# A change to a kernel

A Trainium2 kernel in Tile for eight cores. Each change is traced through the code before it is run; then its result is given, and at the end why.

## The inputs

From the reference program:

~~~python
kernel_name = 'mk_adj_ffn_d1_adj_r2_b4e8ac'
~~~

The reference program's inputs, by name, type and shape, before any split over the cores:

~~~text
x: bfloat16 [128, 64, 128]
adj: bfloat16 [128, 64, 64]
L0_gnn_W_rel: bfloat16 [128, 128]
L0_gnn_b_rel: bfloat16 [128]
L0_gnn_W_root: bfloat16 [128, 128]
L0_gnn_ln_gamma: bfloat16 [128]
L0_gnn_ln_beta: bfloat16 [128]
L0_ffn_Wg: bfloat16 [8, 128]
L0_ffn_bg: bfloat16 [8]
L0_ffn_W1: bfloat16 [8, 512, 128]
L0_ffn_b1: bfloat16 [8, 512]
L0_ffn_W2: bfloat16 [8, 128, 512]
L0_ffn_b2: bfloat16 [8, 128]
~~~

## The kernel

This version passes the check below.

~~~python
from contextlib import ExitStack
from concourse import bass, mybir
from concourse.masks import make_identity
FP32 = mybir.dt.float32
BF16 = mybir.dt.bfloat16
ALU = mybir.AluOpType
ACTF = mybir.ActivationFunctionType
AX = mybir.AxisListType
P = 128
NT = 8
G = 4
TPG = 2
GT = TPG * P
E = 8
HC = 4
EPS = 1e-5
def input_shard_spec():
    ax = ("core_a", "core_b", "hbm")
    return {"x": (ax, None, None), "adj": (ax, None, None)}
def kernel(tc, ins, outs):
    nc = tc.nc
    with ExitStack() as ctx:
        ctx.enter_context(tc.manual_schedule())
        const = ctx.enter_context(tc.sbuf_pool(name="const", bufs=1))
        work = ctx.enter_context(tc.sbuf_pool(name="work", bufs=2))
        small = ctx.enter_context(tc.sbuf_pool(name="small", bufs=2))
        hpool = ctx.enter_context(tc.sbuf_pool(name="hpool", bufs=4))
        ps_up = ctx.enter_context(tc.psum_pool(name="ps_up", bufs=2))
        ps_acc = ctx.enter_context(tc.psum_pool(name="ps_acc", bufs=2))
        ps_m = ctx.enter_context(tc.psum_pool(name="ps_m", bufs=2))
        dram = ctx.enter_context(tc.tile_pool(name="dram", bufs=1, space=bass.MemoryType.DRAM))
        x_sb = const.tile([P, NT, P], BF16, name="x_sb")
        gb = const.tile([P, 2], BF16, name="gb")
        wcat = const.tile([P, 2, P], BF16, name="wcat")
        adj_sb = const.tile([P, NT, P], BF16, name="adj_sb")
        w1n = const.tile([P, E, HC, P], BF16, name="w1n")
        w2n = const.tile([P, E, P, HC], BF16, name="w2n")
        b1r = const.tile([E, P, HC], BF16, name="b1r")
        pad = const.tile([P, 4, P], BF16, name="pad")
        wg_sb = const.tile([E, P + 1], BF16, name="wg_sb")
        eps_t = const.tile([P, 2], FP32, name="eps_t")
        gbf = const.tile([P, 2], FP32, name="gbf")
        wgp = const.tile([P, 2, P], BF16, name="wgp")
        wgd = const.tile([E, P], FP32, name="wgd")
        wgT = const.tile([P, 2, E], BF16, name="wgT")
        ident = const.tile([P, P], BF16, name="ident")
        adjT = const.tile([P, NT, P], BF16, name="adjT")
        b1n = const.tile([P, HC, E], BF16, name="b1n")
        wT = const.tile([P, E, 2, HC, P], BF16, name="wT")
        zt_bufs = [const.tile([P, TPG, P], BF16, name=f"zb{k}") for k in range(2)]
        cc_bufs = [const.tile([P, TPG, P], BF16, name=f"cb{k}") for k in range(2)]
        xv = ins["x"][:, :, :].flatten().rearrange("(t p d) -> p t d", p=P, d=P)
        av = ins["adj"][:, :, :].rearrange("(t b) i j -> b i t j", b=2)
        w1v = ins["L0_ffn_W1"][:, :, :].rearrange("e (p c) d -> p e c d", c=HC)
        w2v = ins["L0_ffn_W2"][:, :, :].rearrange("e d (p c) -> d e p c", c=HC)
        make_identity(nc, ident[:])
        nc.vector.memset(adj_sb[:], 0.0)
        nc.vector.memset(pad[:], 0.0)
        nc.vector.memset(pad[0:1, 0, :], 1.0)
        nc.vector.memset(eps_t[:, 0:1], EPS)
        nc.vector.memset(eps_t[:, 1:2], EPS * EPS)
        nc.vector.memset(wgp[:], 0.0)
        for k in range(2):
            nc.vector.memset(zt_bufs[k][:], 1.0)
            nc.vector.memset(cc_bufs[k][:], 0.0)
        nc.sync.dma_start(out=x_sb[:, 0:2, :], in_=xv[:, 0:2, :])
        nc.scalar.dma_start(out=wcat[:, 0, :], in_=ins["L0_gnn_W_rel"][:, :])
        nc.scalar.dma_start(out=wcat[:, 1, :], in_=ins["L0_gnn_W_root"][:, :])
        nc.scalar.preload_act_table_set("natural_log_exp_and_others")
        nc.gpsimd.dma_start(out=gb[:, 0:1], in_=ins["L0_gnn_ln_gamma"][:].unsqueeze(1))
        nc.gpsimd.dma_start(out=gb[:, 1:2], in_=ins["L0_gnn_ln_beta"][:].unsqueeze(1))
        nc.gpsimd.dma_start(out=b1r[:], in_=ins["L0_ffn_b1"][:, :].rearrange("e (p c) -> e p c", c=HC))
        nc.sync.dma_start(out=adj_sb[0:64, :, 0:64], in_=av[0])
        nc.sync.dma_start(out=adj_sb[64:128, :, 64:128], in_=av[1])
        nc.sync.dma_start(out=w1n[:, 0:2], in_=w1v[:, 0:2])
        nc.sync.dma_start(out=w2n[:, 0:2], in_=w2v[:, 0:2])
        nc.sync.dma_start(out=x_sb[:, 2:4, :], in_=xv[:, 2:4, :])
        nc.gpsimd.dma_start(out=pad[0:1, 1, :], in_=ins["L0_gnn_b_rel"][:].unsqueeze(0))
        nc.gpsimd.dma_start(out=wg_sb[:, 0:P], in_=ins["L0_ffn_Wg"][:, :])
        nc.gpsimd.dma_start(out=wg_sb[:, P:P + 1], in_=ins["L0_ffn_bg"][:].unsqueeze(1))
        nc.sync.dma_start(out=w1n[:, 2:4], in_=w1v[:, 2:4])
        nc.sync.dma_start(out=w2n[:, 2:4], in_=w2v[:, 2:4])
        nc.sync.dma_start(out=w1n[:, 4:8], in_=w1v[:, 4:8])
        nc.sync.dma_start(out=w2n[:, 4:8], in_=w2v[:, 4:8])
        nc.sync.dma_start(out=x_sb[:, 4:NT, :], in_=xv[:, 4:NT, :])
        nc.sync.dma_start(out=pad[0:E, 2, :], in_=ins["L0_ffn_b2"][:, :])
        def prep_gate():
            nc.vector.tensor_scalar(out=wgd[:], in0=wg_sb[:, 0:P], scalar1=wg_sb[:, P - 1:P], scalar2=None,
                                    op0=ALU.subtract)
            nc.vector.tensor_copy(wgd[:, P - 1:P], wg_sb[:, P:P + 1])
            nc.vector.tensor_copy(wgp[0:E, 0, :], wgd[:])
            nc.vector.tensor_tensor(out=wgp[0:E, 1, :], in0=wgd[:], in1=wgp[0:E, 0, :], op=ALU.subtract)
            pwg = ps_acc.tile([P, 2, P], BF16, name="acc")
            nc.tensor.transpose(pwg[:, 0, :], wgp[:, 0, :], ident[:])
            nc.tensor.transpose(pwg[:, 1, :], wgp[:, 1, :], ident[:])
            nc.vector.tensor_copy(wgT[:], pwg[:, :, 0:E])
        def prep_adj(q, eng):
            pa = ps_acc.tile([P, 4, P], BF16, name="acc")
            for k in range(4):
                nc.tensor.transpose(pa[:, k, :], adj_sb[:, 4 * q + k, :], ident[:])
            if eng:
                nc.scalar.copy(adjT[:, 4 * q:4 * q + 4, :], pa[:])
            else:
                nc.vector.tensor_copy(adjT[:, 4 * q:4 * q + 4, :], pa[:])
        def prep_b1():
            pb = ps_acc.tile([P, HC, E], BF16, name="acc")
            for c in range(HC):
                nc.tensor.transpose(pb[:, c, :], b1r[:, :, c], ident[0:E, 0:E])
            nc.vector.tensor_copy(b1n[:], pb[:])
        w1p_t = {}
        pw_t = {}
        def prep_sub(e):
            w1p = work.tile([P, HC, P], BF16, name="w1p", bufs=3)
            w1p_t[e] = w1p
            nc.gpsimd.tensor_tensor(out=w1p[:, :, 0:P - 1], in0=w1n[:, e, :, 0:P - 1],
                                    in1=w1n[:, e, :, P - 1:P].to_broadcast([P, HC, P - 1]), op=ALU.subtract)
            nc.gpsimd.tensor_copy(w1p[:, :, P - 1:P], b1n[:, :, e].unsqueeze(2))
        def prep_w2(e):
            pw_t[e] = ps_up.tile([P, 2, HC, P], BF16, name="pup")
            for c in range(HC):
                nc.tensor.transpose(pw_t[e][:, 1, c, :], w2n[:, e, :, c], ident[:])
        def prep_w1(e, eng):
            for c in range(HC):
                nc.tensor.transpose(pw_t[e][:, 0, c, :], w1p_t[e][:, c, :], ident[:])
            if eng == 0:
                nc.vector.tensor_copy(wT[:, e], pw_t[e][:])
            else:
                nc.scalar.copy(wT[:, e], pw_t[e][:])
        def ln_stats(src, tag):
            st = small.tile([P, TPG, 6], FP32, name="st" + tag)
            mv = small.tile([P, TPG, 2], FP32, name="mv" + tag)
            for t in range(TPG):
                nc.vector.bn_stats(out=st[:, t, :], in_=src[:, t, :])
            for t in range(TPG):
                nc.vector.bn_aggr(out=mv[:, t, :], in_=st[:, t, :])
            return mv
        mine = const.tile([P, NT, P], BF16, name="mine")
        every = [const.tile([P, 8, TPG, P], BF16, name=f"every{g}") for g in range(G)]
        def front(g, res):
            early = nc.vector if g == 0 else nc.gpsimd
            xg = x_sb[:, TPG * g:TPG * (g + 1), :]
            mv = ln_stats(xg, "a")
            yield
            lnv = small.tile([P, 2, TPG], FP32, name="lnv")
            rr = small.tile([P, 2, TPG], FP32, name="rr")
            nc.scalar.activation(lnv[:, 1, :], mv[:, :, 1], ACTF.Ln, bias=eps_t[:, 1:2], scale=1.0 + EPS)
            nc.scalar.activation(rr[:, 1, :], lnv[:, 1, :], ACTF.Exp, scale=-0.5)
            nc.scalar.activation(lnv[:, 0, :], mv[:, :, 1], ACTF.Ln, bias=eps_t[:, 0:1], scale=1.0)
            nc.scalar.activation(rr[:, 0, :], lnv[:, 0, :], ACTF.Exp, scale=-0.5)
            yield
            hn = work.tile([P, TPG, P], BF16, name="hn")
            for t in range(TPG):
                nc.vector.tensor_scalar(out=hn[:, t, :], in0=xg[:, t, :], scalar1=mv[:, t, 0:1],
                                        scalar2=rr[:, 1, t:t + 1], op0=ALU.subtract, op1=ALU.mult)
            yield
            pt = ps_m.tile([P, TPG, P], BF16, name="pm")
            for t in range(TPG):
                nc.tensor.transpose(pt[:, t, :], hn[:, t, :], ident[:])
            yield
            hT = work.tile([P, TPG, P], BF16, name="hT")
            if g == 0:
                nc.vector.tensor_scalar(out=hT[:], in0=pt[:], scalar1=gbf[:, 0:1], scalar2=gbf[:, 1:2], op0=ALU.mult, op1=ALU.add)
            else:
                nc.scalar.activation(hT[:], pt[:], ACTF.Identity, bias=gbf[:, 1:2], scale=gbf[:, 0:1])
            ab = small.tile([P, 3, TPG], FP32, name="ab")
            early.tensor_scalar(out=ab[:, 0, :], in0=rr[:, 0, :], scalar1=1.0, scalar2=1.0, op0=ALU.mult, op1=ALU.add)
            early.tensor_tensor(out=ab[:, 1, :], in0=rr[:, 0, :], in1=mv[:, :, 0], op=ALU.mult)
            early.tensor_scalar(out=ab[:, 2, :], in0=ab[:, 1, :], scalar1=-1.0, scalar2=0.0, op0=ALU.mult, op1=ALU.add)
            s = work.tile([P, TPG, P], FP32, name="s")
            for t in range(TPG):
                early.tensor_scalar(out=s[:, t, :], in0=xg[:, t, :], scalar1=ab[:, 0, t:t + 1],
                                    scalar2=ab[:, 2, t:t + 1], op0=ALU.mult, op1=ALU.add)
            yield
            pu = ps_m.tile([P, TPG, P], FP32, name="pm")
            for t in range(TPG):
                nc.tensor.matmul(pu[:, t, :], lhsT=hT[:, t, :], rhs=wcat[:, 0, :], start=(t == 0), stop=(t == TPG - 1))
            pc = ps_m.tile([P, TPG, P], FP32, name="pm")
            for t in range(TPG):
                nc.tensor.matmul(pc[:, t, :], lhsT=hT[:, t, :], rhs=wcat[:, 1, :], start=(t == 0), stop=False)
            for t in range(TPG):
                nc.tensor.matmul(pc[:, t, :], lhsT=pad[:, 0, :], rhs=pad[:, 1, :], start=False, stop=False)
            yield
            u = work.tile([P, TPG, P], BF16, name="u")
            nc.scalar.copy(u[:], pu[:])
            yield
            for t in range(TPG):
                nc.tensor.matmul(pc[:, t, :], lhsT=adjT[:, TPG * g + t, :], rhs=u[:, t, :], start=False, stop=(t == TPG - 1))
            yield
            y = work.tile([P, TPG, P], FP32, name="y", bufs=4)
            nc.vector.scalar_tensor_tensor(out=y[:], in0=pc[:], scalar=0.0, in1=s[:], op0=ALU.max, op1=ALU.add)
            mv2 = ln_stats(y, "b")
            yield
            ln2 = small.tile([P, TPG], FP32, name="ln2")
            nc.scalar.activation(ln2[:], mv2[:, :, 1], ACTF.Ln, bias=eps_t[:, 0:1], scale=1.0)
            r2 = small.tile([P, TPG], FP32, name="r2")
            nc.scalar.activation(r2[:], ln2[:], ACTF.Exp, scale=-0.5)
            yield
            z = zt_bufs[g % 2]
            for t in range(TPG):
                nc.vector.tensor_scalar(out=z[:, t, 0:P - 1], in0=y[:, t, 0:P - 1], scalar1=mv2[:, t, 0:1],
                                        scalar2=r2[:, t:t + 1], op0=ALU.subtract, op1=ALU.mult)
            yield
            pz = ps_m.tile([P, TPG, P], BF16, name="pm")
            for t in range(TPG):
                nc.tensor.transpose(pz[:, t, :], z[:, t, :], ident[:])
            yield
            zT = work.tile([P, GT], BF16, name="zT")
            nc.scalar.copy(zT[:], pz[:].rearrange("p t q -> p (t q)"))
            res["zT"], res["y"] = zT, y
            yield
            pg = ps_m.tile([P, TPG, E], FP32, name="pm")
            for t in range(TPG):
                for k in range(2):
                    nc.tensor.matmul(pg[:, t, :], lhsT=zT[:, t * P:(t + 1) * P], rhs=wgT[:, k, :],
                                     start=(t == 0 and k == 0), stop=(t == TPG - 1 and k == 1))
            yield
            mx = small.tile([P, TPG, 8], FP32, name="mx")
            for t in range(TPG):
                nc.vector.max(out=mx[:, t, :], in_=pg[:, t, :])
            dd = small.tile([P, TPG, E], FP32, name="dd")
            nc.vector.tensor_tensor(out=dd[:], in0=pg[:], in1=mx[:, :, 0:1].to_broadcast([P, TPG, E]), op=ALU.subtract)
            mk = small.tile([P, TPG, E], FP32, name="mk")
            nc.vector.tensor_tensor(out=mk[:], in0=pg[:], in1=mx[:, :, 1:2].to_broadcast([P, TPG, E]), op=ALU.is_ge)
            yield
            ex = small.tile([P, TPG, E], FP32, name="ex")
            nc.scalar.activation(ex[:], dd[:], ACTF.Exp)
            yield
            em = small.tile([P, TPG, E], FP32, name="em")
            nc.vector.tensor_tensor(out=em[:], in0=ex[:], in1=mk[:], op=ALU.mult)
            sm = small.tile([P, TPG], FP32, name="sm")
            nc.vector.reduce_sum(out=sm[:], in_=em[:], axis=AX.X)
            rs = small.tile([P, TPG], FP32, name="rs")
            nc.vector.reciprocal(rs[:], sm[:])
            c = cc_bufs[g % 2]
            if g == 0:
                c32 = small.tile([P, TPG, E], FP32, name="c32")
                nc.vector.tensor_tensor(out=c32[:], in0=em[:], in1=rs[:].unsqueeze(2).to_broadcast([P, TPG, E]), op=ALU.mult)
                nc.vector.tensor_copy(c[:, :, 0:E], c32[:])
                res["c"] = c32
            else:
                nc.vector.tensor_tensor(out=c[:, :, 0:E], in0=em[:], in1=rs[:].unsqueeze(2).to_broadcast([P, TPG, E]), op=ALU.mult)
            yield
            pct = ps_m.tile([P, TPG, P], BF16, name="pm")
            for t in range(TPG):
                nc.tensor.transpose(pct[:, t, :], c[:, t, :], ident[:])
            yield
            cT = work.tile([P, GT], BF16, name="cT")
            nc.vector.tensor_copy(cT[:], pct[:].rearrange("p t q -> p (t q)"))
            res["cT"] = cT
            yield
            if g > 0:
                cd = dram.tile([E, GT], BF16, name=f"cd{g}")
                nc.sync.dma_start(out=cd[:], in_=cT[0:E, :])
                cbc = work.tile([P, E, GT], BF16, name="cbc")
                nc.sync.dma_start(out=cbc[:], in_=cd[:].partition_broadcast(P))
                res["cbc"] = cbc
                yield
        def scale_z(g, k):
            r = res[g]
            if k == 0:
                r["zc"] = work.tile([P, E, GT], BF16, name="zc")
            nc.vector.tensor_tensor(out=r["zc"][:, 2 * k:2 * k + 2, :], in0=r["zT"][:].unsqueeze(1).to_broadcast([P, 2, GT]),
                                    in1=r["cbc"][:, 2 * k:2 * k + 2, :], op=ALU.mult)
        def evac(on_act, pu):
            h = hpool.tile([P, HC, GT], BF16, name="h")
            if on_act:
                nc.scalar.activation(h[:], pu[:], ACTF.Relu)
            else:
                nc.vector.tensor_scalar(out=h[:], in0=pu[:], scalar1=0.0, scalar2=None, op0=ALU.max)
            return h
        def up(e, rhs, on_act):
            pu = ps_up.tile([P, HC, GT], FP32, name="pup")
            for c in range(HC):
                nc.tensor.matmul(pu[:, c, :], lhsT=wT[:, e, 0, c, :], rhs=rhs, start=True, stop=True)
            return evac(on_act, pu)
        def ffn0(r):
            hs = {}
            accs = work.tile([P, TPG, P], FP32, name="accs", bufs=1)
            def down(e):
                pd = ps_acc.tile([P, TPG, P], FP32, name="acc")
                for c in range(HC):
                    for t in range(TPG):
                        nc.tensor.matmul(pd[:, t, :], lhsT=hs[e][:, c, t * P:(t + 1) * P], rhs=wT[:, e, 1, c, :],
                                         start=(c == 0 and t == 0), stop=(c == HC - 1 and t == TPG - 1))
                prev = r["y"] if e == 0 else accs
                for t in range(TPG):
                    nc.vector.scalar_tensor_tensor(out=accs[:, t, :], in0=pd[:, t, :], scalar=r["c"][:, t, e:e + 1],
                                                   in1=prev[:, t, :], op0=ALU.mult, op1=ALU.add)
            for e in range(E):
                hs[e] = up(e, r["zT"][:], e in (0, 1, 3, 4, 6, 7))
                yield
                if e >= 2:
                    down(e - 2)
                    yield
            down(E - 2)
            yield
            down(E - 1)
            pb = ps_acc.tile([P, TPG, P], FP32, name="acc")
            for t in range(TPG):
                nc.tensor.matmul(pb[:, t, :], lhsT=r["cT"][:, t * P:(t + 1) * P], rhs=pad[:, 2, :], start=(t == 0), stop=(t == TPG - 1))
            nc.vector.tensor_tensor(out=mine[:, 0:TPG, :], in0=pb[:], in1=accs[:], op=ALU.add)
            yield
        def ffn(g, r):
            acc = ps_acc.tile([P, TPG, P], FP32, name="acc")
            zc = r["zc"]
            hs = {}
            def down(e, t):
                for c in range(HC):
                    nc.tensor.matmul(acc[:, t, :], lhsT=hs[e][:, c, t * P:(t + 1) * P], rhs=wT[:, e, 1, c, :],
                                     start=False, stop=(e == E - 1 and c == HC - 1 and t == TPG - 1))
            def fin(t0, t1):
                o = mine[:, TPG * g + t0:TPG * g + t1, :]
                nc.vector.tensor_tensor(out=o, in0=acc[:, t0:t1, :], in1=r["y"][:, t0:t1, :], op=ALU.add)
            for e in range(E):
                hs[e] = up(e, zc[:, e, :], e % 2 == 0)
                if e == 1:
                    for t in range(TPG):
                        nc.tensor.matmul(acc[:, t, :], lhsT=r["cT"][:, t * P:(t + 1) * P], rhs=pad[:, 2, :], start=(t == 0), stop=False)
                yield
                if e >= 2:
                    for t in range(TPG):
                        down(e - 2, t)
                    yield
            for e in (E - 2, E - 1):
                for t in range(TPG):
                    down(e, t)
                yield
            fin(0, TPG)
            yield
        def step(gen, n=1):
            for _ in range(n):
                if next(gen, "end") == "end":
                    return False
            return True
        res = [{} for _ in range(G)]
        f = [front(g, res[g]) for g in range(G)]
        step(f[0], 2)
        step(f[1], 1)
        nc.gpsimd.tensor_copy(gbf[:], gb[:])
        step(f[0], 1)
        step(f[1], 1)
        step(f[0], 1)
        prep_adj(0, 1)
        prep_b1()
        prep_sub(0)
        step(f[0], 1)
        step(f[1], 1)
        prep_w2(0)
        step(f[0], 1)
        step(f[1], 1)
        step(f[0], 1)
        prep_w2(1)
        step(f[1], 1)
        step(f[0], 1)
        prep_sub(1)
        prep_w1(0, 1)
        step(f[0], 1)
        step(f[1], 1)
        step(f[0], 1)
        step(f[1], 1)
        prep_gate()
        prep_w1(1, 1)
        step(f[0], 1)
        step(f[1], 1)
        prep_sub(2)
        prep_sub(3)
        step(f[0], 1)
        step(f[1], 1)
        step(f[0], 1)
        step(f[1], 1)
        step(f[0], 1)
        prep_w2(2)
        prep_w1(2, 0)
        step(f[0], 1)
        step(f[1], 1)
        step(f[0], 1)
        step(f[1], 1)
        prep_adj(1, 1)
        step(f[0], 1)
        step(f[1], 1)
        for e in range(4, E):
            prep_sub(e)
        ov = outs[0][:, :, :].flatten().rearrange("(r t p d) -> p r t d", r=8, t=NT, p=P)
        with tc.collective(replica_groups=[list(range(8))], shared_outs=[ev[:] for ev in every], sems=G) as cc:
            inc = [0] * G
            def send(g):
                inc[g] = cc.remote_dma_broadcast_einops(every[g][:], mine[:, TPG * g:TPG * (g + 1), :],
                                                        remote_sem=cc.sems[g], repeat="R p t d -> S p R t d")
            def store(g):
                cc.wait_inc(cc.sems[g], inc[g], acquire=[every[g][:]])
                for t in range(TPG):
                    eng = nc.scalar if (g == G - 1 and t == 1) else nc.sync
                    eng.dma_start(out=ov[:, :, TPG * g + t, :], in_=every[g][:, :, t, :])
            k = 0
            fg = ffn0(res[0])
            while step(fg):
                step(f[1] if k < 8 else f[2])
                if k == 3:
                    step(f[0], 2)
                if k in (0, 2, 4, 6, 8):
                    e = 3 + k // 2
                    prep_w2(e)
                    prep_w1(e, e % 2)
                k += 1
            step(f[1], 100)
            for g in range(1, G):
                for k in range(4):
                    scale_z(g, k)
                fg = ffn(g, res[g])
                k = 0
                while step(fg):
                    if g < 3:
                        if not step(f[2]):
                            step(f[3])
                    k += 1
                    if k == 2:
                        send(g - 1)
                    if k == 10:
                        store(g - 1)
                if g + 1 < G:
                    step(f[g + 1], 100)
            send(G - 1)
            store(G - 1)
~~~

## The check

Each version is built for the chip and then run in the instruction-level simulator with its race detector on. The run must end, and the outputs must be finite and agree with the reference within bounds. A version can fail by a data race, a semaphore race, a deadlock, NaN or inf, wrong values, a read of memory that it has not written, or a refusal by the build. The simulator fills memory that was never written with NaN and refuses most reads of bytes that still belong to an earlier tile. Tile gives a tile its slot at its first write; tiles of one tag take their slots in the order in which the code first writes them, while other ready work may be reordered; a deadlock over slots is found when the kernel is built.

## Change 1, to the kernel above

~~~diff
--- before.py
+++ after.py
@@ -24,7 +24,7 @@
         const = ctx.enter_context(tc.sbuf_pool(name="const", bufs=1))
         work = ctx.enter_context(tc.sbuf_pool(name="work", bufs=2))
         small = ctx.enter_context(tc.sbuf_pool(name="small", bufs=2))
-        hpool = ctx.enter_context(tc.sbuf_pool(name="hpool", bufs=4))
+        hpool = ctx.enter_context(tc.sbuf_pool(name="hpool", bufs=9))
         ps_up = ctx.enter_context(tc.psum_pool(name="ps_up", bufs=2))
         ps_acc = ctx.enter_context(tc.psum_pool(name="ps_acc", bufs=2))
         ps_m = ctx.enter_context(tc.psum_pool(name="ps_m", bufs=2))
@@ -47,39 +47,40 @@
         adjT = const.tile([P, NT, P], BF16, name="adjT")
         b1n = const.tile([P, HC, E], BF16, name="b1n")
         wT = const.tile([P, E, 2, HC, P], BF16, name="wT")
-        zt_bufs = [const.tile([P, TPG, P], BF16, name=f"zb{k}") for k in range(2)]
-        cc_bufs = [const.tile([P, TPG, P], BF16, name=f"cb{k}") for k in range(2)]
+        zt_bufs = [const.tile([P, 2 + 2 * (k == 2), P], BF16, name=f"zb{k}") for k in range(3)]
+        cc_bufs = [const.tile([P, 2 + 2 * (k == 2), P], BF16, name=f"cb{k}") for k in range(3)]
         xv = ins["x"][:, :, :].flatten().rearrange("(t p d) -> p t d", p=P, d=P)
         av = ins["adj"][:, :, :].rearrange("(t b) i j -> b i t j", b=2)
         w1v = ins["L0_ffn_W1"][:, :, :].rearrange("e (p c) d -> p e c d", c=HC)
         w2v = ins["L0_ffn_W2"][:, :, :].rearrange("e d (p c) -> d e p c", c=HC)
-        make_identity(nc, ident[:])
+        nc.sync.dma_start(out=x_sb[:, 0:2, :], in_=xv[:, 0:2, :])
+        nc.scalar.dma_start(out=x_sb[:, 2:4, :], in_=xv[:, 2:4, :])
+        nc.gpsimd.dma_start(out=wcat[:, 0, :], in_=ins["L0_gnn_W_rel"][:, :])
         nc.vector.memset(adj_sb[:], 0.0)
         nc.vector.memset(pad[:], 0.0)
         nc.vector.memset(pad[0:1, 0, :], 1.0)
         nc.vector.memset(eps_t[:, 0:1], EPS)
         nc.vector.memset(eps_t[:, 1:2], EPS * EPS)
         nc.vector.memset(wgp[:], 0.0)
-        for k in range(2):
+        for k in range(3):
             nc.vector.memset(zt_bufs[k][:], 1.0)
             nc.vector.memset(cc_bufs[k][:], 0.0)
-        nc.sync.dma_start(out=x_sb[:, 0:2, :], in_=xv[:, 0:2, :])
-        nc.scalar.dma_start(out=wcat[:, 0, :], in_=ins["L0_gnn_W_rel"][:, :])
-        nc.scalar.dma_start(out=wcat[:, 1, :], in_=ins["L0_gnn_W_root"][:, :])
+        nc.scalar.dma_start(out=w1n[:, 0:2], in_=w1v[:, 0:2])
         nc.scalar.preload_act_table_set("natural_log_exp_and_others")
+        nc.sync.dma_start(out=adj_sb[0:64, :, 0:64], in_=av[0])
+        nc.sync.dma_start(out=adj_sb[64:128, :, 64:128], in_=av[1])
+        make_identity(nc, ident[:])
         nc.gpsimd.dma_start(out=gb[:, 0:1], in_=ins["L0_gnn_ln_gamma"][:].unsqueeze(1))
         nc.gpsimd.dma_start(out=gb[:, 1:2], in_=ins["L0_gnn_ln_beta"][:].unsqueeze(1))
-        nc.gpsimd.dma_start(out=b1r[:], in_=ins["L0_ffn_b1"][:, :].rearrange("e (p c) -> e p c", c=HC))
-        nc.sync.dma_start(out=adj_sb[0:64, :, 0:64], in_=av[0])
-        nc.sync.dma_start(out=adj_sb[64:128, :, 64:128], in_=av[1])
-        nc.sync.dma_start(out=w1n[:, 0:2], in_=w1v[:, 0:2])
+        nc.gpsimd.dma_start(out=wcat[:, 1, :], in_=ins["L0_gnn_W_root"][:, :])
+        nc.gpsimd.tensor_copy(gbf[:], gb[:])
         nc.sync.dma_start(out=w2n[:, 0:2], in_=w2v[:, 0:2])
-        nc.sync.dma_start(out=x_sb[:, 2:4, :], in_=xv[:, 2:4, :])
-        nc.gpsimd.dma_start(out=pad[0:1, 1, :], in_=ins["L0_gnn_b_rel"][:].unsqueeze(0))
-        nc.gpsimd.dma_start(out=wg_sb[:, 0:P], in_=ins["L0_ffn_Wg"][:, :])
-        nc.gpsimd.dma_start(out=wg_sb[:, P:P + 1], in_=ins["L0_ffn_bg"][:].unsqueeze(1))
+        nc.sync.dma_start(out=b1r[:], in_=ins["L0_ffn_b1"][:, :].rearrange("e (p c) -> e p c", c=HC))
         nc.sync.dma_start(out=w1n[:, 2:4], in_=w1v[:, 2:4])
         nc.sync.dma_start(out=w2n[:, 2:4], in_=w2v[:, 2:4])
+        nc.sync.dma_start(out=pad[0:1, 1, :], in_=ins["L0_gnn_b_rel"][:].unsqueeze(0))
+        nc.sync.dma_start(out=wg_sb[:, 0:P], in_=ins["L0_ffn_Wg"][:, :])
+        nc.sync.dma_start(out=wg_sb[:, P:P + 1], in_=ins["L0_ffn_bg"][:].unsqueeze(1))
         nc.sync.dma_start(out=w1n[:, 4:8], in_=w1v[:, 4:8])
         nc.sync.dma_start(out=w2n[:, 4:8], in_=w2v[:, 4:8])
         nc.sync.dma_start(out=x_sb[:, 4:NT, :], in_=xv[:, 4:NT, :])
@@ -109,12 +110,12 @@
             nc.vector.tensor_copy(b1n[:], pb[:])
         w1p_t = {}
         pw_t = {}
-        def prep_sub(e):
+        def prep_sub(e, eng):
             w1p = work.tile([P, HC, P], BF16, name="w1p", bufs=3)
             w1p_t[e] = w1p
-            nc.gpsimd.tensor_tensor(out=w1p[:, :, 0:P - 1], in0=w1n[:, e, :, 0:P - 1],
+            eng.tensor_tensor(out=w1p[:, :, 0:P - 1], in0=w1n[:, e, :, 0:P - 1],
                                     in1=w1n[:, e, :, P - 1:P].to_broadcast([P, HC, P - 1]), op=ALU.subtract)
-            nc.gpsimd.tensor_copy(w1p[:, :, P - 1:P], b1n[:, :, e].unsqueeze(2))
+            eng.tensor_copy(w1p[:, :, P - 1:P], b1n[:, :, e].unsqueeze(2))
         def prep_w2(e):
             pw_t[e] = ps_up.tile([P, 2, HC, P], BF16, name="pup")
             for c in range(HC):
@@ -126,140 +127,161 @@
                 nc.vector.tensor_copy(wT[:, e], pw_t[e][:])
             else:
                 nc.scalar.copy(wT[:, e], pw_t[e][:])
-        def ln_stats(src, tag):
-            st = small.tile([P, TPG, 6], FP32, name="st" + tag)
-            mv = small.tile([P, TPG, 2], FP32, name="mv" + tag)
-            for t in range(TPG):
+        def ln_stats(src, n, tag):
+            st = small.tile([P, n, 6], FP32, name="st" + tag)
+            mv = small.tile([P, n, 2], FP32, name="mv" + tag)
+            for t in range(n):
                 nc.vector.bn_stats(out=st[:, t, :], in_=src[:, t, :])
-            for t in range(TPG):
+            for t in range(n):
                 nc.vector.bn_aggr(out=mv[:, t, :], in_=st[:, t, :])
             return mv
         mine = const.tile([P, NT, P], BF16, name="mine")
-        every = [const.tile([P, 8, TPG, P], BF16, name=f"every{g}") for g in range(G)]
-        def front(g, res):
-            early = nc.vector if g == 0 else nc.gpsimd
-            xg = x_sb[:, TPG * g:TPG * (g + 1), :]
-            mv = ln_stats(xg, "a")
-            yield
-            lnv = small.tile([P, 2, TPG], FP32, name="lnv")
-            rr = small.tile([P, 2, TPG], FP32, name="rr")
+        every = [const.tile([P, 8, 2 if g < 3 else 1, P], BF16, name=f"every{g}") for g in range(G + 1)]
+        def front(k, t0, n, res):
+            sfx = str(n)
+            early = nc.vector if k == 0 else nc.gpsimd
+            xg = x_sb[:, t0:t0 + n, :]
+            mv = ln_stats(xg, n, "a" + sfx)
+            yield
+            lnv = small.tile([P, 2, n], FP32, name="lnv" + sfx)
+            rr = small.tile([P, 2, n], FP32, name="rr" + sfx)
             nc.scalar.activation(lnv[:, 1, :], mv[:, :, 1], ACTF.Ln, bias=eps_t[:, 1:2], scale=1.0 + EPS)
             nc.scalar.activation(rr[:, 1, :], lnv[:, 1, :], ACTF.Exp, scale=-0.5)
             nc.scalar.activation(lnv[:, 0, :], mv[:, :, 1], ACTF.Ln, bias=eps_t[:, 0:1], scale=1.0)
             nc.scalar.activation(rr[:, 0, :], lnv[:, 0, :], ACTF.Exp, scale=-0.5)
             yield
-            hn = work.tile([P, TPG, P], BF16, name="hn")
-            for t in range(TPG):
-                nc.vector.tensor_scalar(out=hn[:, t, :], in0=xg[:, t, :], scalar1=mv[:, t, 0:1],
-                                        scalar2=rr[:, 1, t:t + 1], op0=ALU.subtract, op1=ALU.mult)
-            yield
-            pt = ps_m.tile([P, TPG, P], BF16, name="pm")
-            for t in range(TPG):
+            hn = work.tile([P, n, P], BF16, name="hn" + sfx)
+            if k == 2:
+                hb = small.tile([P, 2, n], FP32, name="hb" + sfx)
+                nc.gpsimd.tensor_tensor(out=hb[:, 0, :], in0=rr[:, 1, :], in1=mv[:, :, 0], op=ALU.mult)
+                nc.gpsimd.tensor_scalar(out=hb[:, 1, :], in0=hb[:, 0, :], scalar1=-1.0, scalar2=0.0, op0=ALU.mult, op1=ALU.add)
+            for t in range(n):
+                if k == 2:
+                    nc.gpsimd.tensor_scalar(out=hn[:, t, :], in0=xg[:, t, :], scalar1=rr[:, 1, t:t + 1],
+                                            scalar2=hb[:, 1, t:t + 1], op0=ALU.mult, op1=ALU.add)
+                else:
+                    nc.vector.tensor_scalar(out=hn[:, t, :], in0=xg[:, t, :], scalar1=mv[:, t, 0:1],
+                                            scalar2=rr[:, 1, t:t + 1], op0=ALU.subtract, op1=ALU.mult)
+            yield
+            pt = ps_m.tile([P, n, P], BF16, name="pm")
+            for t in range(n):
                 nc.tensor.transpose(pt[:, t, :], hn[:, t, :], ident[:])
             yield
-            hT = work.tile([P, TPG, P], BF16, name="hT")
-            if g == 0:
+            hT = work.tile([P, n, P], BF16, name="hT" + sfx)
+            if k == 0:
                 nc.vector.tensor_scalar(out=hT[:], in0=pt[:], scalar1=gbf[:, 0:1], scalar2=gbf[:, 1:2], op0=ALU.mult, op1=ALU.add)
             else:
                 nc.scalar.activation(hT[:], pt[:], ACTF.Identity, bias=gbf[:, 1:2], scale=gbf[:, 0:1])
-            ab = small.tile([P, 3, TPG], FP32, name="ab")
+            ab = small.tile([P, 3, n], FP32, name="ab" + sfx)
             early.tensor_scalar(out=ab[:, 0, :], in0=rr[:, 0, :], scalar1=1.0, scalar2=1.0, op0=ALU.mult, op1=ALU.add)
             early.tensor_tensor(out=ab[:, 1, :], in0=rr[:, 0, :], in1=mv[:, :, 0], op=ALU.mult)
             early.tensor_scalar(out=ab[:, 2, :], in0=ab[:, 1, :], scalar1=-1.0, scalar2=0.0, op0=ALU.mult, op1=ALU.add)
-            s = work.tile([P, TPG, P], FP32, name="s")
-            for t in range(TPG):
+            s = work.tile([P, n, P], FP32, name="s" + sfx)
+            for t in range(n):
                 early.tensor_scalar(out=s[:, t, :], in0=xg[:, t, :], scalar1=ab[:, 0, t:t + 1],
                                     scalar2=ab[:, 2, t:t + 1], op0=ALU.mult, op1=ALU.add)
             yield
-            pu = ps_m.tile([P, TPG, P], FP32, name="pm")
-            for t in range(TPG):
-                nc.tensor.matmul(pu[:, t, :], lhsT=hT[:, t, :], rhs=wcat[:, 0, :], start=(t == 0), stop=(t == TPG - 1))
-            pc = ps_m.tile([P, TPG, P], FP32, name="pm")
-            for t in range(TPG):
+            pu = ps_m.tile([P, n, P], FP32, name="pm")
+            for t in range(n):
+                nc.tensor.matmul(pu[:, t, :], lhsT=hT[:, t, :], rhs=wcat[:, 0, :], start=(t == 0), stop=(t == n - 1))
+            pc = ps_m.tile([P, n, P], FP32, name="pm")
+            for t in range(n):
                 nc.tensor.matmul(pc[:, t, :], lhsT=hT[:, t, :], rhs=wcat[:, 1, :], start=(t == 0), stop=False)
-            for t in range(TPG):
+            for t in range(n):
                 nc.tensor.matmul(pc[:, t, :], lhsT=pad[:, 0, :], rhs=pad[:, 1, :], start=False, stop=False)
             yield
-            u = work.tile([P, TPG, P], BF16, name="u")
+            u = work.tile([P, n, P], BF16, name="u" + sfx)
             nc.scalar.copy(u[:], pu[:])
             yield
-            for t in range(TPG):
-                nc.tensor.matmul(pc[:, t, :], lhsT=adjT[:, TPG * g + t, :], rhs=u[:, t, :], start=False, stop=(t == TPG - 1))
-            yield
-            y = work.tile([P, TPG, P], FP32, name="y", bufs=4)
+            for t in range(n):
+                nc.tensor.matmul(pc[:, t, :], lhsT=adjT[:, t0 + t, :], rhs=u[:, t, :], start=False, stop=(t == n - 1))
+            yield
+            y = work.tile([P, n, P], FP32, name="y" + sfx, bufs=2)
             nc.vector.scalar_tensor_tensor(out=y[:], in0=pc[:], scalar=0.0, in1=s[:], op0=ALU.max, op1=ALU.add)
-            mv2 = ln_stats(y, "b")
-            yield
-            ln2 = small.tile([P, TPG], FP32, name="ln2")
+            mv2 = ln_stats(y, n, "b" + sfx)
+            yield
+            ln2 = small.tile([P, n], FP32, name="ln2" + sfx)
             nc.scalar.activation(ln2[:], mv2[:, :, 1], ACTF.Ln, bias=eps_t[:, 0:1], scale=1.0)
-            r2 = small.tile([P, TPG], FP32, name="r2")
+            r2 = small.tile([P, n], FP32, name="r2" + sfx)
             nc.scalar.activation(r2[:], ln2[:], ACTF.Exp, scale=-0.5)
             yield
-            z = zt_bufs[g % 2]
-            for t in range(TPG):
-                nc.vector.tensor_scalar(out=z[:, t, 0:P - 1], in0=y[:, t, 0:P - 1], scalar1=mv2[:, t, 0:1],
-                                        scalar2=r2[:, t:t + 1], op0=ALU.subtract, op1=ALU.mult)
-            yield
-            pz = ps_m.tile([P, TPG, P], BF16, name="pm")
-            for t in range(TPG):
+            z = zt_bufs[k]
+            if k == 2:
+                zb = small.tile([P, 2, n], FP32, name="zb" + sfx)
+                nc.gpsimd.tensor_tensor(out=zb[:, 0, :], in0=r2[:], in1=mv2[:, :, 0], op=ALU.mult)
+                nc.gpsimd.tensor_scalar(out=zb[:, 1, :], in0=zb[:, 0, :], scalar1=-1.0, scalar2=0.0, op0=ALU.mult, op1=ALU.add)
+            for t in range(n):
+                if k == 2:
+                    nc.gpsimd.tensor_scalar(out=z[:, t, 0:P - 1], in0=y[:, t, 0:P - 1], scalar1=r2[:, t:t + 1],
+                                            scalar2=zb[:, 1, t:t + 1], op0=ALU.mult, op1=ALU.add)
+                else:
+                    nc.vector.tensor_scalar(out=z[:, t, 0:P - 1], in0=y[:, t, 0:P - 1], scalar1=mv2[:, t, 0:1],
+                                            scalar2=r2[:, t:t + 1], op0=ALU.subtract, op1=ALU.mult)
+            yield
+            pz = ps_m.tile([P, n, P], BF16, name="pm")
+            for t in range(n):
                 nc.tensor.transpose(pz[:, t, :], z[:, t, :], ident[:])
             yield
-            zT = work.tile([P, GT], BF16, name="zT")
+            zT = work.tile([P, n * P], BF16, name="zT" + sfx)
             nc.scalar.copy(zT[:], pz[:].rearrange("p t q -> p (t q)"))
-            res["zT"], res["y"] = zT, y
-            yield
-            pg = ps_m.tile([P, TPG, E], FP32, name="pm")
-            for t in range(TPG):
-                for k in range(2):
-                    nc.tensor.matmul(pg[:, t, :], lhsT=zT[:, t * P:(t + 1) * P], rhs=wgT[:, k, :],
-                                     start=(t == 0 and k == 0), stop=(t == TPG - 1 and k == 1))
-            yield
-            mx = small.tile([P, TPG, 8], FP32, name="mx")
-            for t in range(TPG):
+            for j in range(n // 2):
+                res[j]["zT"] = zT[:, j * GT:(j + 1) * GT]
+                res[j]["y"] = y[:, 2 * j:2 * j + 2, :]
+            yield
+            pg = ps_m.tile([P, n, E], FP32, name="pm")
+            for t in range(n):
+                for j in range(2):
+                    nc.tensor.matmul(pg[:, t, :], lhsT=zT[:, t * P:(t + 1) * P], rhs=wgT[:, j, :],
+                                     start=(t == 0 and j == 0), stop=(t == n - 1 and j == 1))
+            yield
+            mx = small.tile([P, n, 8], FP32, name="mx" + sfx)
+            for t in range(n):
                 nc.vector.max(out=mx[:, t, :], in_=pg[:, t, :])
-            dd = small.tile([P, TPG, E], FP32, name="dd")
-            nc.vector.tensor_tensor(out=dd[:], in0=pg[:], in1=mx[:, :, 0:1].to_broadcast([P, TPG, E]), op=ALU.subtract)
-            mk = small.tile([P, TPG, E], FP32, name="mk")
-            nc.vector.tensor_tensor(out=mk[:], in0=pg[:], in1=mx[:, :, 1:2].to_broadcast([P, TPG, E]), op=ALU.is_ge)
-            yield
-            ex = small.tile([P, TPG, E], FP32, name="ex")
+            dd = small.tile([P, n, E], FP32, name="dd" + sfx)
+            nc.vector.tensor_tensor(out=dd[:], in0=pg[:], in1=mx[:, :, 0:1].to_broadcast([P, n, E]), op=ALU.subtract)
+            mk = small.tile([P, n, E], FP32, name="mk" + sfx)
+            nc.vector.tensor_tensor(out=mk[:], in0=pg[:], in1=mx[:, :, 1:2].to_broadcast([P, n, E]), op=ALU.is_ge)
+            yield
+            ex = small.tile([P, n, E], FP32, name="ex" + sfx)
             nc.scalar.activation(ex[:], dd[:], ACTF.Exp)
             yield
-            em = small.tile([P, TPG, E], FP32, name="em")
+            em = small.tile([P, n, E], FP32, name="em" + sfx)
             nc.vector.tensor_tensor(out=em[:], in0=ex[:], in1=mk[:], op=ALU.mult)
-            sm = small.tile([P, TPG], FP32, name="sm")
+            sm = small.tile([P, n], FP32, name="sm" + sfx)
             nc.vector.reduce_sum(out=sm[:], in_=em[:], axis=AX.X)
-            rs = small.tile([P, TPG], FP32, name="rs")
+            rs = small.tile([P, n], FP32, name="rs" + sfx)
             nc.vector.reciprocal(rs[:], sm[:])
-            c = cc_bufs[g % 2]
-            if g == 0:
-                c32 = small.tile([P, TPG, E], FP32, name="c32")
-                nc.vector.tensor_tensor(out=c32[:], in0=em[:], in1=rs[:].unsqueeze(2).to_broadcast([P, TPG, E]), op=ALU.mult)
+            c = cc_bufs[k]
+            if k == 0:
+                c32 = small.tile([P, n, E], FP32, name="c32" + sfx)
+                nc.vector.tensor_tensor(out=c32[:], in0=em[:], in1=rs[:].unsqueeze(2).to_broadcast([P, n, E]), op=ALU.mult)
                 nc.vector.tensor_copy(c[:, :, 0:E], c32[:])
-                res["c"] = c32
-            else:
-                nc.vector.tensor_tensor(out=c[:, :, 0:E], in0=em[:], in1=rs[:].unsqueeze(2).to_broadcast([P, TPG, E]), op=ALU.mult)
-            yield
-            pct = ps_m.tile([P, TPG, P], BF16, name="pm")
-            for t in range(TPG):
+                res[0]["c"] = c32
+            else:
+                nc.vector.tensor_tensor(out=c[:, :, 0:E], in0=em[:], in1=rs[:].unsqueeze(2).to_broadcast([P, n, E]), op=ALU.mult)
+            yield
+            pct = ps_m.tile([P, n, P], BF16, name="pm")
+            for t in range(n):
                 nc.tensor.transpose(pct[:, t, :], c[:, t, :], ident[:])
             yield
-            cT = work.tile([P, GT], BF16, name="cT")
+            cT = work.tile([P, n * P], BF16, name="cT" + sfx)
             nc.vector.tensor_copy(cT[:], pct[:].rearrange("p t q -> p (t q)"))
-            res["cT"] = cT
-            yield
-            if g > 0:
-                cd = dram.tile([E, GT], BF16, name=f"cd{g}")
-                nc.sync.dma_start(out=cd[:], in_=cT[0:E, :])
-                cbc = work.tile([P, E, GT], BF16, name="cbc")
-                nc.sync.dma_start(out=cbc[:], in_=cd[:].partition_broadcast(P))
-                res["cbc"] = cbc
+            for j in range(n // 2):
+                res[j]["cT"] = cT[:, j * GT:(j + 1) * GT]
+            yield
+            if k > 0:
+                for j in range(n // 2):
+                    cd = dram.tile([E, GT], BF16, name=f"cd{k}{j}")
+                    nc.sync.dma_start(out=cd[:], in_=cT[0:E, j * GT:(j + 1) * GT])
+                    cbc = work.tile([P, E, GT], BF16, name="cbc", bufs=3)
+                    nc.sync.dma_start(out=cbc[:], in_=cd[:].partition_broadcast(P))
+                    res[j]["cbc"] = cbc
                 yield
         def scale_z(g, k):
             r = res[g]
             if k == 0:
                 r["zc"] = work.tile([P, E, GT], BF16, name="zc")
-            nc.vector.tensor_tensor(out=r["zc"][:, 2 * k:2 * k + 2, :], in0=r["zT"][:].unsqueeze(1).to_broadcast([P, 2, GT]),
+            nc.vector.tensor_tensor(out=r["zc"][:, 2 * k:2 * k + 2, :], in0=r["zT"].unsqueeze(1).to_broadcast([P, 2, GT]),
                                     in1=r["cbc"][:, 2 * k:2 * k + 2, :], op=ALU.mult)
         def evac(on_act, pu):
             h = hpool.tile([P, HC, GT], BF16, name="h")
@@ -287,7 +309,7 @@
                     nc.vector.scalar_tensor_tensor(out=accs[:, t, :], in0=pd[:, t, :], scalar=r["c"][:, t, e:e + 1],
                                                    in1=prev[:, t, :], op0=ALU.mult, op1=ALU.add)
             for e in range(E):
-                hs[e] = up(e, r["zT"][:], e in (0, 1, 3, 4, 6, 7))
+                hs[e] = up(e, r["zT"], e != 5)
                 yield
                 if e >= 2:
                     down(e - 2)
@@ -304,6 +326,7 @@
             acc = ps_acc.tile([P, TPG, P], FP32, name="acc")
             zc = r["zc"]
             hs = {}
+            last = g == G - 1
             def down(e, t):
                 for c in range(HC):
                     nc.tensor.matmul(acc[:, t, :], lhsT=hs[e][:, c, t * P:(t + 1) * P], rhs=wT[:, e, 1, c, :],
@@ -311,113 +334,122 @@
             def fin(t0, t1):
                 o = mine[:, TPG * g + t0:TPG * g + t1, :]
                 nc.vector.tensor_tensor(out=o, in0=acc[:, t0:t1, :], in1=r["y"][:, t0:t1, :], op=ALU.add)
+            ts = (0,) if last else (0, 1)
             for e in range(E):
-                hs[e] = up(e, zc[:, e, :], e % 2 == 0)
+                hs[e] = up(e, zc[:, e, :], e % 2 == 0 or e == 5)
                 if e == 1:
                     for t in range(TPG):
                         nc.tensor.matmul(acc[:, t, :], lhsT=r["cT"][:, t * P:(t + 1) * P], rhs=pad[:, 2, :], start=(t == 0), stop=False)
                 yield
                 if e >= 2:
-                    for t in range(TPG):
+                    for t in ts:
                         down(e - 2, t)
                     yield
             for e in (E - 2, E - 1):
-                for t in range(TPG):
+                for t in ts:
                     down(e, t)
                 yield
-            fin(0, TPG)
-            yield
+            if last:
+                fin(0, 1)
+                yield
+                for e in range(E):
+                    down(e, 1)
+                fin(1, 2)
+                yield
+            else:
+                fin(0, TPG)
+                yield
         def step(gen, n=1):
             for _ in range(n):
                 if next(gen, "end") == "end":
                     return False
             return True
         res = [{} for _ in range(G)]
-        f = [front(g, res[g]) for g in range(G)]
+        f = [front(0, 0, 2, res[0:1]), front(1, 2, 2, res[1:2]), front(2, 4, 4, res[2:4])]
+        V, PL = nc.vector, nc.gpsimd
+        step(f[0], 2)
+        step(f[1], 2)
+        step(f[0], 2)
+        prep_adj(0, 1)
+        prep_sub(0, PL)
+        step(f[0], 1)
+        step(f[0], 1)
+        prep_b1()
+        prep_w2(0)
+        step(f[1], 2)
+        step(f[0], 2)
+        prep_sub(1, PL)
+        step(f[0], 1)
+        step(f[1], 1)
+        prep_w1(0, 1)
+        step(f[1], 1)
+        prep_w2(1)
+        step(f[0], 1)
+        step(f[1], 2)
+        prep_gate()
+        step(f[0], 1)
+        prep_w1(1, 1)
+        step(f[0], 1)
+        step(f[1], 1)
+        step(f[0], 1)
+        prep_sub(2, V)
+        prep_sub(3, PL)
+        step(f[0], 1)
+        prep_w2(2)
+        step(f[1], 1)
+        prep_w1(2, 0)
         step(f[0], 2)
         step(f[1], 1)
-        nc.gpsimd.tensor_copy(gbf[:], gb[:])
-        step(f[0], 1)
-        step(f[1], 1)
-        step(f[0], 1)
-        prep_adj(0, 1)
-        prep_b1()
-        prep_sub(0)
-        step(f[0], 1)
-        step(f[1], 1)
-        prep_w2(0)
-        step(f[0], 1)
-        step(f[1], 1)
-        step(f[0], 1)
-        prep_w2(1)
-        step(f[1], 1)
-        step(f[0], 1)
-        prep_sub(1)
-        prep_w1(0, 1)
-        step(f[0], 1)
-        step(f[1], 1)
-        step(f[0], 1)
-        step(f[1], 1)
-        prep_gate()
-        prep_w1(1, 1)
-        step(f[0], 1)
-        step(f[1], 1)
-        prep_sub(2)
-        prep_sub(3)
-        step(f[0], 1)
-        step(f[1], 1)
-        step(f[0], 1)
-        step(f[1], 1)
-        step(f[0], 1)
-        prep_w2(2)
-        prep_w1(2, 0)
-        step(f[0], 1)
-        step(f[1], 1)
-        step(f[0], 1)
-        step(f[1], 1)
-        prep_adj(1, 1)
-        step(f[0], 1)
-        step(f[1], 1)
-        for e in range(4, E):
-            prep_sub(e)
+        step(f[0], 1)
         ov = outs[0][:, :, :].flatten().rearrange("(r t p d) -> p r t d", r=8, t=NT, p=P)
-        with tc.collective(replica_groups=[list(range(8))], shared_outs=[ev[:] for ev in every], sems=G) as cc:
-            inc = [0] * G
-            def send(g):
-                inc[g] = cc.remote_dma_broadcast_einops(every[g][:], mine[:, TPG * g:TPG * (g + 1), :],
-                                                        remote_sem=cc.sems[g], repeat="R p t d -> S p R t d")
-            def store(g):
-                cc.wait_inc(cc.sems[g], inc[g], acquire=[every[g][:]])
-                for t in range(TPG):
-                    eng = nc.scalar if (g == G - 1 and t == 1) else nc.sync
-                    eng.dma_start(out=ov[:, :, TPG * g + t, :], in_=every[g][:, :, t, :])
+        with tc.collective(replica_groups=[list(range(8))], shared_outs=[ev[:] for ev in every], sems=G + 1) as cc:
+            chunks = [(0, 2), (2, 2), (4, 2), (6, 1), (7, 1)]
+            inc = {}
+            def send(j):
+                t0, n = chunks[j]
+                inc[j] = cc.remote_dma_broadcast_einops(every[j][:], mine[:, t0:t0 + n, :],
+                                                        remote_sem=cc.sems[j], repeat="R p t d -> S p R t d")
+            def store(j):
+                t0, n = chunks[j]
+                cc.wait_inc(cc.sems[j], inc[j], acquire=[every[j][:]])
+                for t in range(n):
+                    nc.sync.dma_start(out=ov[:, :, t0 + t, :], in_=every[j][:, :, t, :])
             k = 0
             fg = ffn0(res[0])
             while step(fg):
-                step(f[1] if k < 8 else f[2])
+                step(f[1])
+                if k >= 5:
+                    step(f[2])
+                if k == 5:
+                    step(f[0], 2)
                 if k == 3:
-                    step(f[0], 2)
+                    prep_adj(1, 1)
                 if k in (0, 2, 4, 6, 8):
                     e = 3 + k // 2
+                    if e < E - 1:
+                        prep_sub(e + 1, V if e + 1 == 5 else PL)
                     prep_w2(e)
                     prep_w1(e, e % 2)
                 k += 1
             step(f[1], 100)
+            for q in range(2):
+                scale_z(1, q)
             for g in range(1, G):
-                for k in range(4):
-                    scale_z(g, k)
                 fg = ffn(g, res[g])
                 k = 0
                 while step(fg):
-                    if g < 3:
-                        if not step(f[2]):
-                            step(f[3])
-                    k += 1
+                    step(f[2])
+                    if k in (0, 3):
+                        scale_z(g, 2 + k // 3)
+                    if k in (10, 12) and g + 1 < G:
+                        scale_z(g + 1, (k - 10) // 2)
                     if k == 2:
                         send(g - 1)
                     if k == 10:
                         store(g - 1)
-                if g + 1 < G:
-                    step(f[g + 1], 100)
-            send(G - 1)
+                    k += 1
+                    if g == G - 1 and k == 17:
+                        send(G - 1)
+            send(G)
             store(G - 1)
+            store(G)
~~~

### Trace

1. Hunks in order.
- Pools: `hpool` goes from 4 to 9 slots. `zt_bufs`/`cc_bufs` become three, the third with four tiles.
- Loads: the queues and order change, `make_identity` moves later, and the `gbf` copy moves up to follow the `gb` loads.
- `prep_sub(e, eng)` gains an engine argument.
- `ln_stats` and `front` take `n`. Groups 2 and 3 merge into one `front(2, 4, 4, ...)`, with some GpSimd arithmetic and tags suffixed by `n`.
- `cbc` goes to 3 slots, and `y` to 2 per size.
- `ffn` for the last group finishes t=0 first, then runs t=1.
- The top-level steps are reordered: `prep_b1`, `prep_sub`, `prep_adj`, `scale_z`.
- The collective has five chunks and `sems=G + 1`.

2. Loads. `gbf` is now copied straight after both `gb` DMAs on the same queue. Issue order on a DMA queue does not prove completion, but the copy reads `gb[:]` and Tile supplies the semaphore for that dependence. `ident` is written before `prep_adj(0, 1)`, its first reader in code order. The `memset` of `pad` and `adj_sb` precedes the DMAs into them. `wgp` is zeroed before `prep_gate`. This hunk leaves no unwritten read.

3. PSUM space. `ps_up` holds [P, 4, 256] fp32, 4 KiB or two banks, times two: 4 banks. `ps_acc` takes 2. `ps_m` with n=4 holds [P, 4, 128] fp32, exactly 2 KiB, so one bank each: 2. The sum is 8 banks, which the Trainium skill's PSUM page gives as the total. It fits exactly.

4. New GpSimd operands. `hb`, `zb`, `rr`, `mv`, `mv2`, `r2`, `xg`, `y`, `hn` and `z` are all SBUF tiles; PSUM operands (`pt`, `pc`, `pg`) stay on Vector or Scalar. The algebra `x*r + (-mean*r)` equals `(x-mean)*r`. The 1.0 that `memset` leaves in column 127 of `z` survives, since the write covers `0:P - 1`. These are legal.

5. `pm` slots, numbering first writes by code order.
- f[0] step 4 gives pt0 (#1). Step 6 gives pu0 (#2) and pc0 (#3), with #1 freed by `hT` in step 5.
- `step(f[1], 2)` then runs steps 3 and 4: pt1 (#4) needs pu0 released, by the `nc.scalar.copy(u[:], pu[:])` of f[0] step 7, which is later in code. Does this cycle? The copy needs only pu0's matmuls, already ahead on TensorE, and no earlier Scalar instruction reads pt1. It does not.
- f[0] step 8 and then 9 free pc0. f[1] step 5 frees pt1, so step 6 gets #5 and #6. f[0] step 12 takes #7 after u1 frees #5; step 14 takes #8 after y1 (f[1] step 9) frees #6, and that step precedes it.
- Before the collective f[0] has reached step 17 and f[1] step 11.

6. The reordered preparation. The new text is:
`prep_adj(0, 1)`, `prep_sub(0, PL)`, `step(f[0], 1)`, `step(f[0], 1)`, `prep_b1()`.
The question is what `prep_sub(0, PL)` reads. Its first instruction reads `w1n[:, 0]`, loaded by `nc.scalar.dma_start(out=w1n[:, 0:2], ...)`. Its second is `eng.tensor_copy(w1p[:, :, P - 1:P], b1n[:, :, e].unsqueeze(2))`, which reads `b1n[:, :, 0]`.

7. Who writes `b1n`? The tile comes from `const.tile([P, HC, E], BF16, name="b1n")`. No `memset` or DMA names it; the DMA fills `b1r`. The only writer is `nc.vector.tensor_copy(b1n[:], pb[:])` inside `prep_b1()`, and `prep_b1()` is called once. In the old text it stood directly before `prep_sub(0)`; in the new text it comes after `prep_sub(0, PL)` and two front steps.

8. Could reordering or dependence tracking save the read? Dependences come from the traced access order. When the GpSimd copy is traced, `b1n` has no earlier write, so no read-after-write edge can point to the later Vector copy; at most that write is ordered after the read. Since a tile gets its slot at its first write, the read also meets a tile that has none. The bytes are unwritten on every schedule. Were the read carried out, NaN would enter column 127 of `w1p` for expert 0, then `wT[:, 0]` by `prep_w1(0, 1)` and the FFN. The unwritten read itself comes before any such NaN.

9. Later `prep_sub` calls: expert 1 follows `prep_b1()`, as do 2, 3 and those in the loop (`prep_sub(e + 1, ...)` at k=0, 2, 4, 6 gives experts 4 to 7). Their `b1n` is written. With three `w1p` slots, expert 3 needs slot 0 freed by `prep_w1(0, 1)`, which is earlier.

10. ffn0 and the merged front. `ffn0` succeeds in 2 + 12 + 1 + 1 = 16 steps. f[2] advances at k=5..15, 11 steps; `prep_adj(1, 1)` at k=3 precedes its step 8. In group 1, step 20 falls at k=8, so `scale_z(2, 0)` at k=10 finds `zT` and `cbc`. `zc` for q=2,3 is written at k=0 and k=3; `up(4)` comes with a later step (first trips e=0, 1; e=4 begins at the seventh step, k=6). The order holds.

11. Last group. `hs[0]`..`hs[7]` all stay live until the t=1 pass; 8 ≤ 9 slots. `fin(0, 1)` reads `acc` while the t=1 chain is still open; the Trainium skill allows a synchronised read of a partial sum mid-group, and Tile orders the bank. The start at t=0 clears the bank's bits, and the t=1 matmuls go on without a start, so accumulation holds. `send(3)` runs after the 17th success, where `fin(0, 1)` has written tile 6. `send(4)` follows `fin(1, 2)`. `inc` keys 0..4 are each set before the matching `store`, with a separate semaphore for each.

12. Weighing. The rest of the traced restructuring holds. The one certain fault is the `b1n` read in `prep_sub(0, PL)` ahead of its sole writer. The forecast is a read of never-written memory, possibly raised while Tile places the tile; a NaN report is the less likely form.

Verdict before the run: it reads memory that it has not written, or goes out of bounds (chance of passing: 3 in 100).

### Result

The version read memory that it had not written, or went out of bounds.

~~~text
concourse.bass_interp.WorkerFailure: Worker process crashed during simulation: 1 (exit code 1), 2 (exit code 1), 3 (exit code 1), 4 (exit code 1), 5 (exit code 1), 6 (exit code 1), 7 (exit code 1), 8 (exit code 1)
Worker 1 raised RuntimeError: Attempt to read data for sbuf tensor b1n_135 (id: 22) accessed memory that's uninitialized
(The other workers' errors are in this exception's `raised`, and on stderr.)
~~~

## Trying a fix

Steps 6 to 8 found this fault: `b1n_135` is the tile `b1n`, whose column 0 `prep_sub(0, PL)` copies before `prep_b1()` writes it. The repair must put the write first; moving `prep_sub(0, PL)` below keeps the new TensorE order. Every later `prep_sub` already follows `prep_b1()`.

~~~diff
--- before.py
+++ after.py
@@ -372,8 +372,8 @@
         step(f[0], 2)
         prep_adj(0, 1)
+        step(f[0], 1)
+        step(f[0], 1)
+        prep_b1()
         prep_sub(0, PL)
-        step(f[0], 1)
-        step(f[0], 1)
-        prep_b1()
         prep_w2(0)
         step(f[1], 2)
~~~

The copy from `b1n` now follows its only writer, and `prep_w1(0, 1)` still comes later. The two steps of `f[0]` passed over put no work on GpSimd, so the issue order on each engine stays as it was, and no slot or space count changes. What remains is a fault that the crash hid, most likely in the last group, where `fin(0, 1)` reads `acc` in the middle of its accumulation. That risk seems modest. Chance of passing: 84 in 100.

The patched version stopped with an error in the simulator.

~~~text
concourse.bass_interp.WorkerFailure: Worker process crashed during simulation: 1 (exit code 1), 2 (exit code 1), 3 (exit code 1), 4 (exit code 1), 5 (exit code 1), 6 (exit code 1), 7 (exit code 1), 8 (exit code 1)
Worker 1 raised RuntimeError: Attempt to read from psum tensor acc_1044 but that data is in the middle of an accumulation group.
(The other workers' errors are in this exception's `raised`, and on stderr.)
~~~

### A second try, on top of the first

The first fault is gone, and one that it hid now shows. `acc_1044` is an `acc` tile, read before its accumulation group was stopped. In the last group the bias matmul with `t == 0` starts the group, and `stop` needs `t == TPG - 1` at the last expert. The change moved all t=1 calls of `down` behind `fin(0, 1)`, so that read finds no stop issued. Earlier groups read only after the t=1 stop. Hardware allows a synchronised mid-group read, but this check refuses it. The repair can close the t=0 group before the read while t=1 goes on. A stop on t=0 alone would leave t=1 accumulating without a start in a bank already stopped; a tile for each `t`, with its own start and stop, avoids that and keeps the early `fin(0, 1)`.

~~~diff
--- before.py
+++ after.py
@@ -324,15 +324,15 @@
             yield
         def ffn(g, r):
-            acc = ps_acc.tile([P, TPG, P], FP32, name="acc")
+            last = g == G - 1
+            acc = [ps_acc.tile([P, TPG, P], FP32, name="acc") for _ in range(2 if last else 1)]
             zc = r["zc"]
             hs = {}
-            last = g == G - 1
             def down(e, t):
                 for c in range(HC):
-                    nc.tensor.matmul(acc[:, t, :], lhsT=hs[e][:, c, t * P:(t + 1) * P], rhs=wT[:, e, 1, c, :],
-                                     start=False, stop=(e == E - 1 and c == HC - 1 and t == TPG - 1))
+                    nc.tensor.matmul(acc[t if last else 0][:, t, :], lhsT=hs[e][:, c, t * P:(t + 1) * P], rhs=wT[:, e, 1, c, :],
+                                     start=False, stop=(e == E - 1 and c == HC - 1 and (last or t == TPG - 1)))
             def fin(t0, t1):
                 o = mine[:, TPG * g + t0:TPG * g + t1, :]
-                nc.vector.tensor_tensor(out=o, in0=acc[:, t0:t1, :], in1=r["y"][:, t0:t1, :], op=ALU.add)
+                nc.vector.tensor_tensor(out=o, in0=acc[t0 if last else 0][:, t0:t1, :], in1=r["y"][:, t0:t1, :], op=ALU.add)
             ts = (0,) if last else (0, 1)
             for e in range(E):
@@ -340,5 +340,5 @@
                 if e == 1:
                     for t in range(TPG):
-                        nc.tensor.matmul(acc[:, t, :], lhsT=r["cT"][:, t * P:(t + 1) * P], rhs=pad[:, 2, :], start=(t == 0), stop=False)
+                        nc.tensor.matmul(acc[t if last else 0][:, t, :], lhsT=r["cT"][:, t * P:(t + 1) * P], rhs=pad[:, 2, :], start=(t == 0 or last), stop=False)
                 yield
                 if e >= 2:
~~~

Each half of the last group now starts and stops in its own bank, so `fin(0, 1)` and `fin(1, 2)` both read closed groups. The two tiles fill exactly the two `ps_acc` slots. The tiles of groups 1 and 2 are released by their own `fin`, and nothing else takes `acc` in the last group, so no slot wait can cycle. Earlier groups keep one tile and their flags. What stays unproven is the five-chunk tail with `send(G - 1)` and `send(G)`. Chance of passing: 88 in 100.

The patched version passed the check.

The last run confirms that both faults are gone in the simulator; the patched version was not run on a chip. The patch cures: moving `prep_sub(0, PL)` orders the copy after its writer, and each half of the last group now has its own start and stop. The second part meets a rule of the check: the t=0 sum was already complete when the unpatched `fin(0, 1)` read it. It gives up the spare `ps_acc` slot there, so the t=1 bias matmul waits for group 2's `fin`. Calling `fin(0, 1)` after the t=1 pass would also mend it, losing the early `send(G - 1)`.

## Why change 1 failed

The rule that decides the first fault comes from the code's order together with the message: Tile makes a read wait only for writes that precede it in the program, and adds no wait for a write traced later. In the first kernel `prep_b1()` stood directly before `prep_sub(0)`, which protected the copy.

The second fault has its own rule, which the second message gives: the simulator refuses a read of PSUM data whose accumulation group is still open, even where Tile orders the read. In the first kernel the last group called `fin(0, TPG)` only after the t=1 matmul with `stop` true.

A chip would be harmed by the first fault too (not run): whatever those bytes held would become the bias column of expert 0's first weight, and so reach the output. The second is different: the Trainium skill's PSUM page says that hardware allows a synchronised read of a partial sum in the middle of a group.

The trace in hindsight. The forecast was right, and by the right cause: steps 6 and 7, and step 8 in its account of the missing write, hold and decide the case. Step 8 adds that the read meets a tile without a slot, which did not stop the build: the kernel was built, and the simulator refused the read only because the bytes of `b1n_135` were uninitialized. Step 2 is false in two details that leave its conclusion standing: the first reader of `ident` in code order is the transpose into `pt` in f[0] step 4, which comes before `prep_adj(0, 1)`; and the `gbf` copy does not come straight after the `gb` loads, since the load of `wcat[:, 1, :]` stands between them. The counts of step 10 hold: `ffn0` yields 8 + 6 + 1 + 1 = 16 times, so f[2] takes 11 steps over k=5..15, and its step 20 falls at k=8 of group 1. Step 11 passed the early `fin(0, 1)` by what hardware allows, but the check refuses that read, as the run of the first try shows; so step 12 was false that the rest of the restructuring holds and that the `b1n` read was the one certain fault. Step 12 also held it possible that the first fault would be raised while Tile places the tile; the kernel was built, and the simulator reported the read. In the patched version the t=0 group of the last chunk pair is closed before `fin(0, 1)`, and the five-chunk tail passed with it.

To carry over. When preparation calls are reordered, list for each moved call the bytes it reads and confirm that a write of them still comes earlier in the code, including small operands such as a bias column. When a read of PSUM is moved earlier, or matmuls of its group are moved behind it, confirm also that the matmul that stops the group still comes before the read; what hardware allows is not always what the check accepts.
